# A change to a kernel

A Trainium2 kernel in raw Bass. Each change is traced through the code before it is run; then its result is given, and at the end why.

## The inputs

The reference program's inputs, by name, type and shape:

~~~text
x: float32 [8, 256, 512]
ctx_2048: float32 [8, 256, 512]
L0_xattn_ssm_kernel: float32 [32, 512]
L0_xattn_D: float32 [32]
L0_ffn_w1: float32 [2048, 512]
L0_ffn_b1: float32 [2048]
L0_ffn_w2: float32 [512, 2048]
L0_ffn_b2: float32 [512]
L1_xattn_context_lens: int32 [1]
L1_xattn_Wq: float32 [512, 512]
L1_xattn_bq: float32 [512]
L1_xattn_gq: float32 [512]
L1_xattn_Wk: float32 [512, 512]
L1_xattn_bk: float32 [512]
L1_xattn_gk: float32 [512]
L1_xattn_Wv: float32 [512, 512]
L1_xattn_bv: float32 [512]
L1_xattn_Wk_img: float32 [512, 512]
L1_xattn_bk_img: float32 [512]
L1_xattn_gk_img: float32 [512]
L1_xattn_Wv_img: float32 [512, 512]
L1_xattn_bv_img: float32 [512]
L1_xattn_Wo: float32 [512, 512]
L1_xattn_bo: float32 [512]
L1_ffn_wa: float32 [512, 16]
L1_ffn_rg: float32 [16, 512, 256]
L1_ffn_rgb: float32 [16, 256]
L1_ffn_rw1: float32 [16, 512, 256]
L1_ffn_rb1: float32 [16, 256]
L1_ffn_rw2: float32 [16, 256, 512]
L1_ffn_rb2: float32 [16, 512]
L1_ffn_sg: float32 [2, 512, 256]
L1_ffn_sgb: float32 [2, 256]
L1_ffn_sw1: float32 [2, 512, 256]
L1_ffn_sb1: float32 [2, 256]
L1_ffn_sw2: float32 [2, 256, 512]
L1_ffn_sb2: float32 [2, 512]
~~~

## The kernel

This version passes the check below. Parts that the changes do not touch are left out, as marked.

~~~python
from contextlib import ExitStack, contextmanager
import numpy as np
import concourse.bass as bass
from concourse import mybir
from concourse.alu_op_type import AluOpType as ALU
ACT = mybir.ActivationFunctionType
AX = mybir.AxisListType
F32 = mybir.dt.float32
BF16 = mybir.dt.bfloat16
I32 = mybir.dt.int32
U32 = mybir.dt.uint32
P = 128
B, S, D = 8, 256, 512
TOK = B * S
NT = TOK // P
DC = D // P
TPB = S // P
# ... lines 18 to 29 left out
        self.engine, self.sem, self.start, self.n, self.i, self.per = engine, sem, 0, 0, None, 0
    def at(self):
        return self.start + self.n if self.i is None else self.i * self.per + (self.start + self.n)
    def __call__(self, instruction, wait=True):
# ... lines 34 to 47 left out
class Kernel:
    def __init__(self, nc, ins, out, scratch, ctx):
        self.nc, self.ins, self.out, self.scratch = nc, ins, out, scratch
        sb = lambda name, shape, dt: ctx.enter_context(nc.sbuf_tensor(name, shape, dt))
        self.x = None
        self.ident = sb("ident", [P, P], F32)
        self.ident_b = sb("ident_b", [P, P], BF16)
        self.reverse = sb("reverse", [P, P], F32)
        self.ones = sb("ones", [P, P], F32)
        self.small = sb("small", [P, 8], F32)
        self.pow_half = sb("pow_half", [P, NT], F32)
        self.vectors = sb("vectors", [P, 24], F32)
        self.w1T = self.w2T = None
        self.open_semaphores, self.semaphores = ExitStack(), []
    def semaphore(self, name):
# ... lines 63 to 70 left out
def stage_constants_and_ternary_weights(k):
# ... lines 72 to 74 left out
    with ExitStack() as ctx:
        sb = lambda name, shape, dt: ctx.enter_context(nc.sbuf_tensor(name, shape, dt))
# ... lines 77 to 85 left out
        sem = k.semaphore
# ... lines 87 to 92 left out
        copied_even, dve_step = sem("w_copied_even"), sem("w_dve")
# ... lines 94 to 125 left out
        def _(pool):
# ... lines 127 to 133 left out
            for m, base, step in ((k.ident, 0, -1), (k.ident_b, 0, -1), (k.reverse, 1 - P, 1)):
                pool.affine_select(out=m[:, :], in_=m[:, :], compare_op=ALU.not_equal, fill=1.0, base=base,
                                   pattern=[[step, P]], channel_multiplier=1).then_inc(made, 1)
        @block.scalar
        def _(act):
            act.wait_ge(made, CONSTANTS)
            for wi in range(2):
# ... lines 141 to 146 left out
                act.activation(raw[wi][:, :], raw[wi][:, :], ACT.Identity, bias=k.small[:, 2:3],
                               scale=inv[:, wi:wi + 1]).then_inc(scaled, 1)
# ... lines 149 to 195 left out
def stage_transposes(k, ctxT, qT):
    nc = k.nc
    with ExitStack() as ctx:
        sb = lambda name, shape, dt: ctx.enter_context(nc.sbuf_tensor(name, shape, dt))
        c_in = [sb(f"c_in{i}", [P, D], F32) for i in range(4)]
        xn = [sb(f"xn{i}", [P, D], F32) for i in range(4)]
        stats = sb("t_stats", [P, NT, 6], F32)
# ... lines 203 to 207 left out
        sem = k.semaphore
        c_loaded = [sem(f"t_c{i}") for i in range(4)]
        c_used, transposed, evacuated = sem("t_cused"), sem("t_transposed"), sem("t_evac")
        var_ready, rstd_ready, xn_ready, dve_step = sem("t_var"), sem("t_rstd"), sem("t_xn"), sem("t_dve")
# ... lines 212 to 270 left out
        sb = lambda name, shape, dt: ctx.enter_context(nc.sbuf_tensor(name, shape, dt))
# ... lines 272 to 275 left out
        sem = k.semaphore
# ... lines 277 to 340 left out
def known(n):
    return isinstance(n, int)
# ... lines 343 to 350 left out
def stage_ffn_entry(k, outT, mean, quant, dequant, b1, b2):
    nc = k.nc
    with ExitStack() as ctx:
        sb = lambda name, shape, dt: ctx.enter_context(nc.sbuf_tensor(name, shape, dt))
        part = [sb(f"e_part{i}", [P, DC, P], F32) for i in range(4)]
        stats = sb("e_stats", [P, NT, 6], F32)
        hi, lo, var, tmp, r1 = (sb(f"e_{n}", [P, NT], F32) for n in ("hi", "lo", "var", "tmp", "r1"))
        ps = [ctx.enter_context(nc.psum_tensor(f"ps_e{i}", [P, D], F32)) for i in range(4)]
        sem = k.semaphore
        staged, transposed, added, seen, dve_step, var_ready, r_ready = (
            sem(f"e_{n}") for n in ("staged", "transposed", "added", "seen", "dve", "varr", "rr"))
        b_loaded = k.semaphore("e_bload")
# ... lines 363 to 415 left out
def stage_ffn(k, mean, quant, dequant, b1, b2):
    nc = k.nc
    with ExitStack() as ctx:
        sb = lambda name, shape, dt: ctx.enter_context(nc.sbuf_tensor(name, shape, dt))
# ... lines 420 to 426 left out
        SUM, SQUARE_SUM, NEG_MEAN, VAR, RSTD, AMAX, INV, QUANT, DEQUANT = range(9)
        sc = [sb(f"f_sc{i}", [P, 9], F32) for i in range(2)]
        col = lambda p, c: sc[p][:, c:c + 1]
        psT = ctx.enter_context(nc.psum_tensor("ps_fT", [P, DC, P], BF16))
# ... lines 431 to 433 left out
        sem = lambda name: k.semaphore(("f_" + name))
        dve_step, squared, var_ready = (sem(n) for n in ("dve", "sq", "var"))
# ... lines 436 to 443 left out
        one = lambda a, t: a[:, bass.ds(t, 1)]
# ... lines 445 to 509 left out
        def _(act):
            def copy_qaT(t, p):
                act.wait_ge(qaT_psum, t + 1)
                act.activation(qaT[p][:, :, :], psT[:, :, :], ACT.Copy).then_inc(qaT_ready, 1)
# ... lines 514 to 516 left out
            def square(t, p):
# ... lines 518 to 522 left out
                act.activation(col(p, VAR), col(p, SQUARE_SUM), ACT.Identity, scale=1.0 / FF, bias=k.small[:, 3:4]).then_inc(var_ready, 1)
            def copy_qbT(t, p):
                act.wait_ge(qbT_psum, t * 2 + 1)
                act.activation(qbT[p][:, 0:8, :], psQ[0][:, :, :], ACT.Copy).then_inc(qbT_ready[0], 1)
# ... lines 527 to 529 left out
            def scale(t, p):
                act.wait_ge(quant_ready, t + 1)
                act.activation(h[p][:, :], h[p][:, :], ACT.Identity, bias=k.small[:, 2:3],
                               scale=col(p, QUANT)).then_inc(h_scaled, 1)
# ... lines 534 to 623 left out
HEADS, HD = 16, 32
HC = P // HD
UNITS = HEADS // 2
VC = HD + 1
# ... lines 628 to 630 left out
    return bass.AP(tensor=src.tensor, offset=0, ap=[[0, P], [1, n]])
def three_products(pe, out, stationary, moving, first=True, last=True):
    for n, (a, b) in enumerate(((0, 0), (0, 1), (1, 0))):
        instruction = pe.matmul(out, stationary[a], moving[b], start=first and n == 0, stop=last and n == 2)
    return instruction
def square_sums(pe, k, out, sq):
    for t in range(TPB):
        for c in range(DC):
            last = pe.matmul(out[:, t:t + 1], sq[:, c, t * P:(t + 1) * P], k.ones[:, 0:1], start=(c == 0), stop=(c == DC - 1))
    return last
def spread_on_diagonals(dve, k, diag, r):
# ... lines 642 to 650 stand in the diff
        c_hi = [sb(f"kv_chi{i}", [P, DC, S], BF16) for i in range(2)]
        c_lo = [sb(f"kv_clo{i}", [P, DC, S], BF16) for i in range(2)]
        u = [sb(f"kv_u{i}", [P, DC, S], F32) for i in range(2)]
        sq = sb("kv_sq", [P, DC, S], F32)
        v, r = (sb(f"kv_{n}", [P, TPB], F32) for n in ("v", "r"))
        diag = sb("kv_diag", [P, TPB, P], F32)
        kn = sb("kv_kn", [P, DC, S], F32)
        k_hi = [sb(f"kv_khi{i}", [P, DC, S], BF16) for i in range(2)]
        k_lo = [sb(f"kv_klo{i}", [P, DC, S], BF16) for i in range(2)]
# ... lines 660 to 663 left out
        stats = sb("kv_stats", [P, NT, 6], F32)
        x_var, tmp = (sb(f"kv_{n}", [P, NT], F32) for n in ("xvar", "tmp"))
        psW = ctx.enter_context(nc.psum_tensor("ps_kw", [P, P], F32))
        psK = [ctx.enter_context(nc.psum_tensor(f"ps_k{i}", [P, 2, S], F32)) for i in range(2)]
        psV = [ctx.enter_context(nc.psum_tensor(f"ps_v{i}", [P, D], F32)) for i in range(2)]
        psR = ctx.enter_context(nc.psum_tensor("ps_r", [P, 2, S], F32))
        sem = lambda name: k.semaphore(("k_" + name))
        c_high, c_low, k_psum, v_psum, squared, sum_psum, var_ready, r_ready, diag_ready, r_psum = (
# ... lines 672 to 679 stand in the diff
        vtile = lambda a, b, t: a[:, bass.ds(b * 2 + t, 1), :, 0:HD]
        def stack_count(b, p):
            return b * (KEY_INCS // 2) + (2 - p) * (KEY_INCS // 2)
        def batches(engine, step, last=B - 1, beside=lambda b: None):
# ... lines 684 to 692 left out
        first = lambda b: known(b) and b == 0
        exists = lambda b: not known(b) or 0 <= b < B
        @block.gpsimd
        def _(pool):
            pool.memset(rows[:, :], 0.0).then_inc(rows_zeroed, 1)
# ... lines 698 to 711 stand in the diff
            batches(pool, step)
            pool.wait_ge(x_var_ready, 1)
            pool.tensor_tensor(x_rstd[:, :], x_var[:, :], k.pow_half[:, :], ALU.pow)
        @block.sync
# ... lines 716 to 722 stand in the diff
                sp.dma_start(raw[n % 2][:, :, :], k.ins[names[n]].rearrange("(c p) n -> p c n", p=P)).then_inc(w_loaded[n % 2], 16)
            load(0)
            load(1)
            sp.wait_ge(rows_zeroed, 1)
            for place, name in (("bk", "L1_xattn_bk_img"), ("gk", "L1_xattn_gk_img"), ("bq", "L1_xattn_bq"), ("gq", "L1_xattn_gq")):
                sp.dma_start(rows[ROWS[place]:ROWS[place] + DC, :], k.ins[name].rearrange("(c p) -> c p", p=P)).then_inc(rows_loaded, 16)
            for place, name in (("sgb", "L1_ffn_sgb"), ("sb1", "L1_ffn_sb1")):
                for e in range(2):
                    row = ROWS[place] + 2 * e
                    sp.dma_start(rows[row:row + 2, :], k.ins[name][e, :].rearrange("(c p) -> c p", p=P)).then_inc(rows_loaded, 16)
            sp.dma_start(vbias[:, :], broadcast_rows(k.ins["L1_xattn_bv_img"], D)).then_inc(b_loaded, 16)
            for n in (2, 3):
                sp.wait_ge(w_low, n - 1)
                load(n)
            for p in range(2):
                sp.sem_inc(stacked[p], KEY_INCS)
            batches(sp, step)
            for p in range(2):
                sp.wait_ge(stacked[p], (B // 2 + 1) * KEY_INCS)
        @block.scalar
        def _(act):
            def split_context(b, p):
                act.activation(c_hi[p][:, :, :], ctxT[:, :, at(b)], ACT.Copy).then_inc(c_high, 1)
# ... lines 746 to 762 left out
            def products(b, p):
                for t in range(2):
                    act.wait_ge(v_full, b * 2 + (t + 1))
                    act.activation(vtile(v_hi, b, t), heads(vf[t][:, :]), ACT.Copy).then_inc(v_high, 1)
# ... lines 767 to 769 left out
            def high(b, p):
                act.wait_ge(normed, b * DC + DC)
                act.wait_ge(stacked[p], stack_count(b, p))
                act.activation(k_hi[p][:, :, :], kn[:, :, :], ACT.Copy).then_inc(k_high, 1)
            def split_weights(n):
                act.wait_ge(w_loaded[n % 2], 16 * (n // 2 + 1))
                act.activation(split[n][:, 0, :, :], raw[n % 2][:, :, :], ACT.Copy).then_inc(w_high, 1)
# ... lines 777 to 780 left out
            act.wait_ge(vectors_ready, 1)
            batches(act, step, B, lambda b: split_weights(b + 2) if b < 2 else None)
        @block.vector
        def _(dve):
            def split_context(b, p):
                dve.wait_ge(c_high, b + 1)
                dve.tensor_tensor(c_lo[p][:, :, :], ctxT[:, :, at(b)], c_hi[p][:, :, :], ALU.subtract).then_inc(c_low, 1)
            def step(b, p):
                if exists(b - 1):
                    normalise(b - 1, 1 - p)
                if exists(b):
                    products(b, p)
                    for t in range(TPB):
                        tile = bass.ds(b * TPB + t, 1)
                        dve.bn_stats(stats[:, tile, :], k.x[:, tile, :]).then_inc(stat_done, 1)
            def products(b, p):
                for t in range(2):
# ... lines 798 to 800 left out
                    dve.tensor_tensor(vf[t][:, :], psV[t][:, :], vbias[:, :], ALU.add).then_inc(v_full, 1)
# ... lines 802 to 807 left out
                dve.tensor_scalar(v[:, :], psR[:, 0, 0:TPB], 1.0 / D, RMS_EPS, ALU.mult, ALU.add).then_inc(var_ready, 1)
                dve.wait_ge(r_ready, b + 1)
                spread_on_diagonals(dve, k, diag, r).then_inc(diag_ready, 1)
            def normalise(b, p):
# ... lines 812 to 814 left out
                for c in range(DC):
                    dve.scalar_tensor_tensor(kn[:, c, :], u[p][:, c, :], vectors[:, ROWS["gk"] + c:ROWS["gk"] + c + 1],
                                             psR[:, 1, :], ALU.mult, ALU.mult).then_inc(normed, 1)
                dve.wait_ge(k_high, b + 1)
                dve.tensor_tensor(k_lo[p][:, :, :], kn[:, :, :], k_hi[p][:, :, :], ALU.subtract).then_inc(k_low, 1)
            def split_weights(n):
                dve.wait_ge(w_high, n + 1)
                dve.tensor_tensor(split[n][:, 1, :, :], raw[n % 2][:, :, :], split[n][:, 0, :, :], ALU.subtract).then_inc(w_low, 1)
            def beside(b):
                if b < 2:
                    split_weights(b + 2)
                elif b == B - 1:
                    dve.wait_ge(stat_done, NT)
                    mean_var(link, dve, stats, x_mean[:, :], x_var[:, :], tmp[:, :], LN_EPS)
                    dve.sem_inc(x_var_ready, 1)
# ... lines 830 to 834 left out
            dve.wait_ge(rows_turned, 1)
            dve.tensor_copy(vectors[:, :], psW[:, 0:vectors.shape[1]]).then_inc(vectors_ready, 1)
            dve.wait_ge(vectors_ready, 1)
            dve.wait_ge(b_loaded, 16)
            batches(dve, step, B, beside)
        @block.tensor
        def _(pe):
            def keys(b, p):
# ... lines 843 to 851 left out
            def spread(b):
                pe.wait_ge(diag_ready, b + 1)
                pe.matmul(psR[:, 1, :], k.ones[:, :], diag[:, :, :].rearrange("p t q -> p (t q)"), start=True, stop=True)\
                  .then_inc(r_psum, 1)
            def values(b, p, t):
                if not first(b):
                    pe.wait_ge(v_full, b * 2 + (t - 1))
                elif t == 0:
                    pe.wait_ge(w_low, 2)
# ... lines 861 to 875 left out
                    values(b, p, 0)
                    values(b, p, 1)
                    sums(b)
            pe.wait_ge(rows_loaded, 16 * 8)
# ... lines 880 to 886 stand in the diff
        two = lambda name, shape, dt: [sb(f"{name}{i}", shape, dt) for i in range(2)]
        bo = sb("at_bo", [P, D], F32)
        xn = two("at_xn", [P, D], F32)
        x_hi, x_lo = sb("at_xhi", [P, DC, S], BF16), sb("at_xlo", [P, DC, S], BF16)
        qn, sq = sb("at_qn", [P, DC, S], F32), sb("at_sq", [P, DC, S], F32)
        v, r = (sb(f"at_{n}", [P, TPB], F32) for n in ("v", "r"))
        diag = sb("at_diag", [P, TPB, P], F32)
        q_hi, q_lo = sb("at_qhi", [P, DC, S], BF16), sb("at_qlo", [P, DC, S], BF16)
# ... lines 895 to 902 stand in the diff
        o = two("at_o", [P, 2, D], F32)
# ... lines 904 to 910 stand in the diff
        b_loaded, dve_step, maxes_zeroed, stat_done = (sem(n) for n in ("bl", "dve", "mz", "sd"))
        s_psum, max_read, maxes_ready, m_psum, maxT_ready, st_psum, exped, p_high, p_low, o_psum, o_read = (
            sem(n) for n in ("sp", "mr", "mx", "mp", "mt", "stp", "ex", "ph", "pl", "op", "od"))
        xn_ready, biased, xt_psum, x_high, x_low, q_psum, squared, normed, q_high, q_low = (
# ... lines 915 to 920 stand in the diff
        xtile = lambda t: k.x[:, bass.ds(t, 1), :]
        one = lambda a, t: a[:, bass.ds(t, 1)]
        in_q = lambda b, ahead: not known(b) or 0 <= b + ahead < B
        in_g = lambda b, u, off: not known(b) or 0 <= b * UNITS + u + off < B * UNITS
        G = UNITS
        def stack_count(b, p):
            return b * (STACK_INCS // 2) + (2 - p) * (STACK_INCS // 2)
        def steps(engine, step, link=None, per=0):
            for b in range(-2, 2):
                for u in range(UNITS):
                    step(b, b % 2, u)
            with (link.loop((B - 4) // 2, per) if link else engine.Fori(0, (B - 4) // 2)) as i:
                for p in range(2):
                    for u in range(UNITS):
                        step(i * 2 + (p + 2), p, u)
            for b in range(B - 2, B + 1):
                for u in range(UNITS):
                    step(b, b % 2, u)
        @block.sync
        def _(sp):
            sp.dma_start(bo[:, :], broadcast_rows(k.ins["L1_xattn_bo"], D)).then_inc(b_loaded, 16)
            def step(b, p, u):
# ... lines 943 to 953 stand in the diff
                              .then_inc(stacked[1 - p], 16)
# ... lines 955 to 961 stand in the diff
                if u == 5 and in_q(b, 2):
                    for t in range(2):
                        pool.wait_ge(xn_ready, b * 2 + (4 + t + 1))
                        pool.tensor_tensor(xtile(b * 2 + (4 + t)), xtile(b * 2 + (4 + t)), bo[:, :].unsqueeze(1), ALU.add)\
                            .then_inc(biased, 1)
# ... lines 967 to 974 stand in the diff
            steps(pool, step)
        @block.scalar
        def _(act):
            def biased_and_squared(q, c):
                act.wait_ge(q_psum, q * DC + (c + 1))
                if c == 0 and (not known(q) or q):
                    act.wait_ge(normed, q * DC)
                bias = vectors[:, ROWS["bq"] + c:ROWS["bq"] + c + 1]
                act.activation(qn[:, c, :], psP[1 - c % 2][:, 0:S], ACT.Identity, bias=bias).then_inc(squared, 1)
                act.activation(sq[:, c, :], psP[1 - c % 2][:, 0:S], ACT.Square, bias=bias).then_inc(squared, 1)
            def step(b, p, u):
# ... lines 986 to 991 stand in the diff
                        act.wait_ge(stacked[p], stack_count(b, p))
                    act.activation(q_hi[:, :, :], qn[:, :, :], ACT.Copy).then_inc(q_high, 1)
                if u == 3 and in_q(b, -1):
                    for t in range(2):
                        act.wait_ge(ot_psum, b * 2 + (t - 1))
                        act.activation(o_hi[:, :, t * P:(t + 1) * P], psP[1 - t][:, :].rearrange("p (c t) -> p c t", c=DC),
                                       ACT.Copy).then_inc(ot_high, 1)
                if u == 6 and in_q(b, 2):
                    for t in range(2):
                        act.wait_ge(xt_psum, b * 2 + (4 + t + 1))
                        act.activation(x_hi[:, :, t * P:(t + 1) * P], psP[1 - t][:, :].rearrange("p (c t) -> p c t", c=DC),
                                       ACT.Copy).then_inc(x_high, 1)
# ... lines 1004 to 1006 left out
                if in_g(b, u, 0):
                    g = b * G + u
                    act.wait_ge(st_psum, g + 1)
                    if not known(b) or g >= 2:
                        act.wait_ge(p_low, g - 1)
                    act.activation(pf[u % 2][:, :, :, :], psT[:, :, :, :], ACT.Exp, scale=SCORE_SCALE).then_inc(exped, 1)
                    act.wait_ge(exped, g + 1)
                    act.activation(ph[u % 4][:, :, :, :], pf[u % 2][:, :, :, :], ACT.Copy).then_inc(p_high, 1)
# ... lines 1015 to 1027 stand in the diff
                        dve.wait_ge(y_psum, b * 2 + (t - 1))
                        dve.wait_ge(biased, b * 2 + (t - 1))
# ... lines 1030 to 1036 stand in the diff
                        half = slice(t * P, (t + 1) * P)
                        dve.tensor_tensor(o_lo[:, :, half], psP[1 - t][:, :].rearrange("p (c t) -> p c t", c=DC),
                                          o_hi[:, :, half], ALU.subtract).then_inc(ot_low, 1)
                if u == 6 and in_q(b, 2):
                    for t in range(2):
                        dve.wait_ge(x_high, b * 2 + (4 + t + 1))
                        half = slice(t * P, (t + 1) * P)
                        dve.tensor_tensor(x_lo[:, :, half], psP[1 - t][:, :].rearrange("p (c t) -> p c t", c=DC),
                                          x_hi[:, :, half], ALU.subtract).then_inc(x_low, 1)
# ... lines 1046 to 1057 stand in the diff
                if in_g(b, u, -2):
                    dve.wait_ge(o_psum, g - 1)
                    uo = (u - 2) % UNITS
                    po = p if u >= 2 else 1 - p
                    link(dve.reciprocal(rden[:, :], psO[:, :, HD]))
                    dst = o[po][:, :, uo * 2 * HD:(uo + 1) * 2 * HD].rearrange("p q (j d) -> p j q d", j=2)
                    dve.tensor_tensor(dst, psO[:, :, 0:HD].rearrange("p (j q) d -> p j q d", j=2),
                                      rden[:, :].rearrange("p (j q) -> p j q", j=2).unsqueeze(3).broadcast_to([P, 2, 2, HD]),
                                      ALU.mult).then_inc(o_read, 1)
                if u == 0 and in_q(b, 1):
                    dve.wait_ge(sum_psum, b + 2)
                    dve.tensor_scalar(v[:, :], psP[0][:, 0:TPB], 1.0 / D, RMS_EPS, ALU.mult, ALU.add).then_inc(var_ready, 1)
                if u == 1 and in_q(b, 1):
                    dve.wait_ge(r_psum, b + 2)
                    for c in range(DC):
                        dve.scalar_tensor_tensor(qn[:, c, :], qn[:, c, :], vectors[:, ROWS["gq"] + c:ROWS["gq"] + c + 1],
                                                 psP[0][:, S:], ALU.mult, ALU.mult).then_inc(normed, 1)
                for t in range(2):
                    if u == 4 + t and in_q(b, -1):
                        dve.wait_ge(y_added, b * 2 + (t - 1))
                        dve.bn_stats(stats[:, bass.ds(b * 2 + (t - 2), 1), :], xtile(b * 2 + (t - 2))).then_inc(stat_done, 1)
                if u == 4 and in_q(b, 2):
                    for t in range(2):
                        tile = b * 2 + (4 + t)
                        if not known(b) or b + 2 >= 1:
# ... lines 1083 to 1089 stand in the diff
                if u == 0:
                    pe.wait_ge(stacked[p], stack_count(b, p))
                    pe.wait_ge(k_loaded[p], b * 8 + 8 * (2 - p))
                if not known(g) or g:
                    pe.wait_ge(max_read, g)
# ... lines 1095 to 1109 stand in the diff
                if not known(g) or g:
                    pe.wait_ge(o_read, g)
                for j in range(2):
                    for q in range(2):
                        cols = slice(q * P, (q + 1) * P)
                        for n, (pr, vv) in enumerate(((ph, v_hi), (ph, v_lo), (pl, v_hi))):
                            for kc in range(2):
                                last = pe.matmul(psO[:, 2 * j + q, :], pr[u % 4][:, j, kc, cols],
                                                 vv[:, bass.ds(b * 2 + kc, 1), 2 * u + j, :].rearrange("p o d -> p (o d)"),
                                                 start=(n == 0 and kc == 0), stop=(n == 2 and kc == 1))
                last.then_inc(o_psum, 1)
            def transposed_scores(b, p, u, g):
                pe.wait_ge(maxT_ready, g + 1)
                if not known(g) or g:
                    pe.wait_ge(exped, g)
# ... lines 1125 to 1134 stand in the diff
                    pe.wait_ge(x_high, q * 2 + 2)
                    pe.wait_ge(x_low, q * 2 + 1)
                if c >= 2:
                    pe.wait_ge(squared, q * (2 * DC) + 2 * (c - 1))
# ... lines 1139 to 1147 left out
            def step(b, p, u):
                g = b * G + u
                if in_g(b, u, 0):
                    transposed_scores(b, p, u, g)
                if in_g(b, u, 2):
# ... lines 1153 to 1159 stand in the diff
                        if not known(b) or b >= 1:
                            pe.wait_ge(y_added, b * 2 + (t - 1))
                        for c in range(DC):
                            last = pe.transpose(psP[1 - t][:, c * P:(c + 1) * P], xn[t][:, c * P:(c + 1) * P], k.ident[:, :])
# ... lines 1164 to 1170 left out
                if u == 1 and in_q(b, 1):
                    pe.wait_ge(diag_ready, b + 2)
                    pe.matmul(psP[0][:, S:], k.ones[:, :], diag[:, :, :].rearrange("p t q -> p (t q)"), start=True, stop=True)\
                      .then_inc(r_psum, 1)
                if u == 2 and in_q(b, -1):
                    pe.wait_ge(o_read, b * G)
# ... lines 1177 to 1182 left out
                for t in range(2):
                    if u == 3 + t and in_q(b, -1):
                        pe.wait_ge(ot_low, b * 2 + (t - 1))
                        for c in range(DC):
                            last = three_products(pe, psP[1 - t][:, :], [a[:, c, t * P:(t + 1) * P] for a in (o_hi, o_lo)],
                                                  [ow[:, s, c, :] for s in range(2)], c == 0, c == DC - 1)
                        last.then_inc(y_psum, 1)
                if u == 6 and in_q(b, 2):
                    queries(b + 2, 0)
                    queries(b + 2, 1)
# ... lines 1193 to 1198 stand in the diff
FE = 256
F2 = FE // P
CHUNK = 256
ST = CHUNK // P
CH = TOK // CHUNK
BLK = 128
NBLK = (2 * TOK + E_N * (BLK - 1)) // BLK
# ... lines 1206 to 1209 left out
def stage_router(k, stats, xaff, sgu, sd, sel, gu_bias, down_bias, shared_bias):
    nc = k.nc
    with ExitStack() as ctx:
        sb = lambda name, shape, dt: ctx.enter_context(nc.sbuf_tensor(name, shape, dt))
        two = lambda name, shape, dt: [sb(f"{name}{i}", shape, dt) for i in range(2)]
# ... lines 1215 to 1226 left out
        w_loaded, w_high = [k.semaphore(f"r_w{i}") for i in range(6)], k.semaphore("r_whi")
# ... lines 1228 to 1230 left out
        sem = lambda name: k.semaphore(("r_" + name))
        wa_loaded, dve_step, var_ready, rstd_ready, xn_ready, added, x_psum, xT_ready, x_high, x_low, logits, exped = (
            sem(n) for n in ("wa", "dve", "var", "rstd", "xn", "add", "xp", "xT", "xh", "xl", "log", "ex"))
        bias_zeroed, bias_loaded, bias_high, x_stored = (sem(n) for n in ("bz", "bl", "bh", "xst"))
# ... lines 1235 to 1283 left out
        def _(dve):
# ... lines 1285 to 1288 left out
            link(dve.tensor_copy(sel[:, :, :], marks[:, :].unsqueeze(2).broadcast_to([P, E_N, P])), wait=False)
            dve.wait_ge(rstd_ready, 1)
            def normalise(t, p):
# ... lines 1292 to 1295 left out
                scale = (mean[:, bass.ds(t, 1)], rstd[:, bass.ds(t, 1)], ALU.subtract, ALU.mult)
                dve.tensor_scalar(xn[p][:, :], row(k.x, t), *scale).then_inc(xn_ready, 1)
            def split(t, p, q):
                dve.wait_ge(rows_high, t + 1)
                dve.tensor_tensor(rows[q][:, 1, :], xn[p][:, :], rows[q][:, 0, :], ALU.subtract).then_inc(rows_low, 1)
                dve.wait_ge(x_high, t + 1)
                dve.tensor_tensor(turned[q][:, 1, :, :], xT[p][:, :, :], turned[q][:, 0, :, :], ALU.subtract).then_inc(x_low, 1)
# ... lines 1303 to 1320 left out
            for n in range(6):
                dve.wait_ge(w_high, n + 1)
# ... lines 1323 to 1372 left out
def stage_route_and_shared(k, xaff, sgu, sd, shared_bias, W, expert, token, target, weight):
    nc = k.nc
    with ExitStack() as ctx:
        sb = lambda name, shape, dt: ctx.enter_context(nc.sbuf_tensor(name, shape, dt))
        two = lambda name, shape, dt: [sb(f"{name}{i}", shape, dt) for i in range(2)]
# ... lines 1378 to 1383 left out
        both = sb("s_both", [P, NT, E_N], F32)
        before = sb("s_before", [P, P], F32)
# ... lines 1386 to 1397 left out
        ones = sb("s_ones", [P, P], BF16)
# ... lines 1399 to 1408 left out
        sem = lambda name: k.semaphore(("s_" + name))
        consts, both_ready, counted, dve_step, slots_ready, scattered = (sem(n) for n in ("co", "bo", "ct", "dve", "sl", "sc"))
# ... lines 1411 to 1460 left out
        def _(pool):
# ... lines 1462 to 1466 left out
            pool.affine_select(out=before[:, :], in_=k.ones[:, :], compare_op=ALU.is_gt, fill=0.0, base=0,
                               pattern=[[1, P]], channel_multiplier=-1).then_inc(consts, 1)
# ... lines 1469 to 1646 left out
def stage_experts(k, W, sel, gu_bias, down_bias, expert, token, target, weight):
    nc = k.nc
    with ExitStack() as ctx:
        sb = lambda name, shape, dt: ctx.enter_context(nc.sbuf_tensor(name, shape, dt))
        two = lambda name, shape, dt: [sb(f"{name}{i}", shape, dt) for i in range(2)]
# ... lines 1652 to 1661 left out
        sem = lambda name: k.semaphore(("e_" + name))
        rows_loaded, raw_loaded, stored = ([sem(f"{n}{i}") for i in range(2)] for n in ("rl", "wl", "st"))
        x_psum, x_high, x_low, u_psum, gelu_done, y_full, yT_psum, y_high, y_low, d_psum, out_ready, w_high, w_low = (
# ... lines 1665 to 1669 left out
        def steps(engine, step):
            for n in range(-2, 3):
                step(n, n % 2)
            with engine.Fori(0, (NBLK - 5) // 2) as i:
                for p in range(2):
                    step(i * 2 + (p + 3), 1 - p)
            for n in range(3 + (NBLK - 5) // 2 * 2, NBLK + 3):
                step(n, n % 2)
# ... lines 1678 to 1751 left out
        def _(dve):
# ... lines 1753 to 1755 left out
            def down_weights(j, p):
                dve.wait_ge(w_high, j + 1)
                dve.tensor_tensor(w2[p][:, 1, :], raw[p][:, :], w2[p][:, 0, :], ALU.subtract).then_inc(w_low, 1)
# ... lines 1759 to 1763 left out
            def gate(j, p):
                dve.wait_ge(gelu_done, j + 1)
                dve.tensor_tensor(y[p][:, :], psU[p][:, FE:], y[p][:, :], ALU.mult).then_inc(y_full, 1)
# ... lines 1767 to 1777 left out
        def _(pe):
            def turn(j, p):
                pe.wait_ge(rows_loaded[p], half(j, p, 16) + 16)
# ... lines 1781 to 1807 left out
            def down(j, p, e):
                pe.wait_ge(y_low, j + 1)
                pe.wait_ge(w_low, j + 1)
# ... lines 1811 to 1832 left out
def stage_combine(k, out):
    nc = k.nc
    with ExitStack() as ctx:
        sb = lambda name, shape, dt: ctx.enter_context(nc.sbuf_tensor(name, shape, dt))
# ... lines 1837 to 1839 left out
        sem = lambda name: k.semaphore(("m_" + name))
# ... lines 1841 to 1870 left out
def build(nc, ins, out, scratch):
    with ExitStack() as ctx:
        k = Kernel(nc, ins, out, scratch, ctx)
        left = lambda stack, name, shape, dt: stack.enter_context(nc.sbuf_tensor(name, shape, dt))
        residual = ExitStack()
        k.x = residual.enter_context(nc.sbuf_tensor("x_res", [P, NT, D], F32, side="right"))
        stats = left(ctx, "stats", [P, NT, 6], F32)
        with ExitStack() as attention:
            with ExitStack() as context:
                ctxT = context.enter_context(nc.sbuf_tensor("ctxT", [P, DC, TOK], F32, side="right"))
# ... lines 1881 to 1894 left out
                    stage_ffn(k, mean, quant, dequant, b1, b2)
                k.retire_semaphores()
                ks = scratch["keys"]
                v_hi = left(attention, "v_hi", [P, NT, HEADS, VC], BF16)
# ... lines 1899 to 1912 stand in the diff
            weight = left(moe, "weight", [P, NBLK], F32)
            one_hot = left(moe, "one_hot", [P, E_N, P], BF16)
            gu_bias, down_bias = (left(moe, n, [P, D], BF16) for n in ("gu_bias", "down_bias"))
            with ExitStack() as shared:
                shared_bias = left(shared, "shared_bias", [P, D], BF16)
                xaff = left(shared, "xaff", [P, NT, E_N], F32)
                sgu = left(shared, "sgu", [P, 2, SH_N, 2, DC * FE], BF16)
                sd = left(shared, "sd", [P, 2, SH_N, F2 * D], BF16)
# ... lines 1921 to 1923 left out
                stage_route_and_shared(k, xaff, sgu, sd, shared_bias, W, expert, token, target, weight)
            stage_experts(k, W, one_hot, gu_bias, down_bias, expert, token, target, weight)
        stage_combine(k, out)
# ... lines 1927 to 1933 stand in the diff
               "slots": nc.dram_tensor("slot_table", [NBLK * BLK, 2], F32, kind="Internal").ap(),
               "results": nc.dram_tensor("expert_results", [2 * TOK + NBLK * BLK, D], F32, kind="Internal").ap()}
    build(nc, ins, out, scratch)
# ... lines 1937 to 1953 left out
~~~

## The check

Each version is built for the chip and then run in the instruction-level simulator with its race detector on. The run must end, and the outputs must be finite and agree with the reference within bounds. A version can fail by a data race, a semaphore race, a deadlock, NaN or inf, wrong values, a read of memory that it has not written, or a refusal by the build. The simulator fills memory that was never written with NaN and refuses most reads of bytes that still belong to an earlier tile.

## Change 1, to the kernel above

~~~diff
--- before.py
+++ after.py
@@ -642,9 +642,11 @@
     for t in range(TPB):
         last = dve.tensor_scalar(diag[:, t, :], k.ident[:, :], r[:, t:t + 1], None, ALU.mult)
     return last
-KEY_INCS = 16 * 4
-STACK_INCS = 16 * HC * 4
-def stage_keys_values(k, ctxT, kw, vw, qw, ow, vectors, vbias, ks, v_hi, v_lo, x_mean, x_rstd, sel):
+PARTS = 3
+STACK = PARTS * HD
+KEY_INCS = 16 * PARTS
+STACK_INCS = 16 * HC * PARTS
+def stage_keys_values(k, ctxT, kw, vw, qw, ow, vectors, vbias, ks, v_hi, v_lo, x_mean, x_rstd):
     nc = k.nc
     with ExitStack() as ctx:
         sb = lambda name, shape, dt: ctx.enter_context(nc.sbuf_tensor(name, shape, dt))
@@ -672,8 +674,8 @@
             sem(n) for n in ("ch", "cl", "kp", "vp", "sq", "sp", "vr", "rr", "di", "rp"))
         normed, k_high, k_low, v_full, v_high = (sem(n) for n in ("norm", "kh", "kl", "vf", "vh"))
         stacked, w_loaded = [sem("st0"), sem("st1")], [sem("wl0"), sem("wl1")]
-        w_high, w_low, rows_zeroed, rows_loaded, rows_turned, vectors_ready, dve_step, b_loaded, stat_done, x_var_ready, sel_set = (
-            sem(n) for n in ("wh", "wlo", "rz", "rl", "rt", "ve", "dve", "bl", "sd", "xv", "sel"))
+        w_high, w_low, rows_zeroed, rows_loaded, rows_turned, vectors_ready, dve_step, b_loaded, stat_done, x_var_ready = (
+            sem(n) for n in ("wh", "wlo", "rz", "rl", "rt", "ve", "dve", "bl", "sd", "xv"))
         block = ctx.enter_context(nc.Block())
         at = lambda b: bass.ds(b * S, S)
         heads = lambda a: a.rearrange("p (o h d) -> p o h d", o=1, d=HD)
@@ -698,14 +700,6 @@
             k.clear_retired(pool)
             pool.memset(v_hi[:, :, :, HD:], 1.0)
             pool.memset(v_lo[:, :, :, HD:], 0.0)
-            pool.memset(sel[:, :, :], 1.0).then_inc(sel_set, 1)
-            for j in range(2):
-                pool.wait_ge(sel_set, 1 + 2 * j)
-                pool.affine_select(out=sel[:, j, :], in_=sel[:, j, :], compare_op=ALU.is_ge, fill=0.0,
-                                   base=-2 * j, pattern=[[0, P]], channel_multiplier=1).then_inc(sel_set, 1)
-                pool.wait_ge(sel_set, 2 + 2 * j)
-                pool.affine_select(out=sel[:, j, :], in_=sel[:, j, :], compare_op=ALU.is_ge, fill=0.0,
-                                   base=2 * j + 1, pattern=[[0, P]], channel_multiplier=-1).then_inc(sel_set, 1)
             def step(b, p):
                 pool.wait_ge(var_ready, b + 1)
                 pool.tensor_tensor(r[:, :], v[:, :], k.pow_half[:, 0:TPB], ALU.pow).then_inc(r_ready, 1)
@@ -716,7 +710,7 @@
         def _(sp):
             def step(b, p):
                 sp.wait_ge(k_low, b + 1)
-                for j, part in enumerate((k_hi[p], k_lo[p]) * 2):
+                for j, part in enumerate((k_hi[p], k_lo[p], k_hi[p])):
                     rows = ks[bass.ds(b, 1), j * HD:(j + 1) * HD, :, :, :].rearrange("o d h c s -> (o h) d (c s)")
                     sp.dma_start(rows, part[:, :, :].rearrange("p c s -> p (c s)")).then_inc(stacked[p], 16)
             def load(n):
@@ -880,7 +874,7 @@
             pe.transpose(psW[:, :], rows[:, :], k.ident[:, :]).then_inc(rows_turned, 1)
             pe.wait_ge(w_low, 1)
             batches(pe, step, B)
-def stage_attention(k, ks, v_hi, v_lo, qw, ow, vectors, x_mean, x_rstd, sel, stats):
+def stage_attention(k, ks, v_hi, v_lo, qw, ow, vectors, x_mean, x_rstd, stats):
     nc = k.nc
     with ExitStack() as ctx:
         sb = lambda name, shape, dt: ctx.enter_context(nc.sbuf_tensor(name, shape, dt))
@@ -895,8 +889,7 @@
         qs = two("at_qs", [P, HC, DC, S], BF16)
         kb = two("at_kb", [P, HC, DC, S], BF16)
         negmax = two("at_negmax", [P, 4], F32)
-        maxes = sb("at_maxes", [P, 2, P], BF16)
-        maxT = sb("at_maxT", [P, 2, P], BF16)
+        maxes = two("at_maxes", [P, 2, 2, P], BF16)
         pf = two("at_pf", [P, 2, 2, S], F32)
         ph, pl = ([sb(f"at_{n}{i}", [P, 2, 2, S], BF16) for i in range(4)] for n in ("ph", "pl"))
         rden = sb("at_rden", [P, 4], F32)
@@ -904,7 +897,7 @@
         o_hi, o_lo = sb("at_ohi", [P, DC, S], BF16), sb("at_olo", [P, DC, S], BF16)
         psS = ctx.enter_context(nc.psum_tensor("ps_s", [P, 2, 2, S], F32))
         psT = ctx.enter_context(nc.psum_tensor("ps_st", [P, 2, 2, S], F32))
-        psM = ctx.enter_context(nc.psum_tensor("ps_m", [P, 2, P], BF16))
+        psM = ctx.enter_context(nc.psum_tensor("ps_m", [P, 2, 2, P], BF16))
         psO = ctx.enter_context(nc.psum_tensor("ps_o", [P, 4, VC], F32))
         psP = [ctx.enter_context(nc.psum_tensor(f"ps_p{i}", [P, D], F32)) for i in range(2)]
         sem = lambda name: k.semaphore(("at_" + name))
@@ -915,6 +908,7 @@
             sem(n) for n in ("xn", "bi", "xtp", "xh", "xl", "qp", "sq", "no", "qh", "ql"))
         sum_psum, var_ready, r_ready, diag_ready, r_psum = (sem(n) for n in ("sup", "var", "rr", "di", "rp"))
         ot_psum, ot_high, ot_low, y_psum, y_added = (sem(n) for n in ("otp", "oth", "otl", "yp", "ya"))
+        maxes_high, ones_set = sem("mxh"), sem("os")
         stacked = [sem("st0"), sem("st1")]
         k_loaded = [sem("kl0"), sem("kl1")]
         block = ctx.enter_context(nc.Block())
@@ -943,11 +937,11 @@
                 if u == 2 and in_q(b, 1):
                     if not known(b) or b >= 1:
                         sp.wait_ge(st_psum, b * G)
-                    sp.dma_start(kb[1 - p][:, :, :, :], ks[bass.ds(b + 1, 1), :, :, :, :].rearrange("o p h c s -> (o p) h c s"))\
+                    sp.dma_start(kb[1 - p][0:STACK, :, :, :], ks[bass.ds(b + 1, 1), :, :, :, :].rearrange("o p h c s -> (o p) h c s"))\
                       .then_inc(k_loaded[1 - p], 16)
                 if u == 3 and in_q(b, 1):
-                    for j, part in enumerate((q_hi, q_hi, q_lo, q_lo)):
-                        if j % 2 == 0:
+                    for j, part in enumerate((q_hi, q_hi, q_lo)):
+                        if j != 1:
                             sp.wait_ge((q_high, q_low)[j // 2], b + 2)
                         for h in range(HC):
                             sp.dma_start(qs[1 - p][j * HD:(j + 1) * HD, h, :, :], part[h * HD:(h + 1) * HD, :, :])\
@@ -955,7 +949,8 @@
             steps(sp, step)
         @block.gpsimd
         def _(pool):
-            pool.memset(maxes[:, :, :], 0.0).then_inc(maxes_zeroed, 1)
+            for m in maxes:
+                pool.memset(m[:, :, :, :], 0.0).then_inc(maxes_zeroed, 1)
             k.clear_retired(pool)
             pool.wait_ge(b_loaded, 16)
             def step(b, p, u):
@@ -967,8 +962,17 @@
                 if u == 0 and in_q(b, 1):
                     pool.wait_ge(var_ready, b + 2)
                     pool.tensor_tensor(r[:, :], v[:, :], k.pow_half[:, 0:TPB], ALU.pow).then_inc(r_ready, 1)
+                g = b * G + u
+                if in_g(b, u, 2):
+                    m = negmax[u % 2][:, :].rearrange("p (j q) -> p q j", j=2)
+                    hi, lo = (maxes[u % 2][:, :, :, STACK + n] for n in range(2))
+                    pool.wait_ge(max_read, g + 3)
+                    if not known(b) or g >= 0:
+                        pool.wait_ge(m_psum, g + 1)
+                    pool.tensor_tensor(hi, m, k.ones[:, 0:4].rearrange("p (q j) -> p q j", j=2), ALU.mult).then_inc(maxes_high, 1)
+                    pool.wait_ge(maxes_high, g + 3)
+                    pool.tensor_tensor(lo, m, hi, ALU.subtract).then_inc(maxes_ready, 1)
                 if in_g(b, u, 0):
-                    g = b * G + u
                     pool.wait_ge(p_high, g + 1)
                     pool.tensor_tensor(pl[u % 4][:, :, :, :], pf[u % 2][:, :, :, :], ph[u % 4][:, :, :, :], ALU.subtract)\
                         .then_inc(p_low, 1)
@@ -986,6 +990,11 @@
                 if u == 0 and in_q(b, 1):
                     biased_and_squared(b + 1, 2)
                     biased_and_squared(b + 1, 3)
+                if u == 1 and in_q(b, 1):
+                    act.wait_ge(r_ready, b + 2)
+                    for t in range(TPB):
+                        last = act.activation(diag[:, t, :], k.ident[:, :], ACT.Copy, scale=r[:, t:t + 1])
+                    last.then_inc(diag_ready, 1)
                 if u == 2 and in_q(b, 1):
                     act.wait_ge(normed, b * DC + 2 * DC)
                     if not known(b) or b + 1 >= 1:
@@ -1015,13 +1024,14 @@
             steps(act, step)
         @block.vector
         def _(dve):
+            for a in kb:
+                dve.memset(a[STACK:, :, :, :], 0.0).then_inc(ones_set, 1)
+            dve.wait_ge(ones_set, 2)
+            for a in kb:
+                dve.memset(a[STACK:STACK + 2, :, :, :], 1.0).then_inc(ones_set, 1)
             link = Link(dve, dve_step)
-            dve.wait_ge(maxes_zeroed, 1)
             def step(b, p, u):
                 g = b * G + u
-                if u == 1 and in_q(b, 1):
-                    dve.wait_ge(r_ready, b + 2)
-                    spread_on_diagonals(dve, k, diag, r).then_inc(diag_ready, 1)
                 for t in range(2):
                     if u == 4 + t and in_q(b, -1):
                         tile = b * 2 + (t - 2)
@@ -1030,7 +1040,9 @@
                         dve.tensor_tensor(xtile(tile), xtile(tile), psP[1 - t][:, :].unsqueeze(1), ALU.add).then_inc(y_added, 1)
                 if in_g(b, u, 1):
                     dve.wait_ge(m_psum, g + 2)
-                    dve.tensor_copy(maxT[:, :, :], psM[:, :, :]).then_inc(maxT_ready, 1)
+                    nu, np_ = (u + 1, p) if u + 1 < UNITS else (0, 1 - p)
+                    dve.tensor_copy(qs[np_][STACK:, 2 * (nu % 2):2 * (nu % 2) + 2, nu // 2, :],
+                                    psM[STACK:, :, :, :].rearrange("p j q t -> p j (q t)")).then_inc(maxT_ready, 1)
                 if u == 3 and in_q(b, -1):
                     for t in range(2):
                         dve.wait_ge(ot_high, b * 2 + (t - 1))
@@ -1046,12 +1058,10 @@
                 if in_g(b, u, 2):
                     n = u % 2
                     dve.wait_ge(s_psum, g + 3)
+                    if not known(b) or g >= 0:
+                        dve.wait_ge(maxes_ready, g + 1)
                     dve.tensor_reduce(negmax[n][:, :].rearrange("p (j q) -> p j q", j=2), psS[:, :, :, :], AX.X, ALU.max,
                                       negate=True).then_inc(max_read, 1)
-                    dve.wait_ge(max_read, g + 3)
-                    m = negmax[n][:, :].rearrange("p (j q) -> p q j", j=2)
-                    link(dve.tensor_copy(maxes[:, :, 0:4:2], m))
-                    dve.tensor_tensor(maxes[:, :, 1:4:2], m, maxes[:, :, 0:4:2], ALU.subtract).then_inc(maxes_ready, 1)
                 if u == 2 and in_q(b, 1):
                     dve.wait_ge(q_high, b + 2)
                     dve.tensor_tensor(q_lo[:, :, :], qn[:, :, :], q_hi[:, :, :], ALU.subtract).then_inc(q_low, 1)
@@ -1083,7 +1093,7 @@
                             dve.wait_ge(xt_psum, tile - 1)
                         dve.tensor_scalar(xn[t][:, :], xtile(tile), one(x_mean, tile), one(x_rstd, tile),
                                           ALU.subtract, ALU.mult).then_inc(xn_ready, 1)
-            steps(dve, step, link, 2 * (8 * 2))
+            steps(dve, step, link, 2 * 8)
         @block.tensor
         def _(pe):
             def scores(b, p, u, g):
@@ -1095,15 +1105,16 @@
                 c, h0 = u // 2, 2 * (u % 2)
                 for j in range(2):
                     for q in range(2):
-                        last = pe.matmul(psS[:, j, q, :], qs[p][:, h0 + j, c, q * P:(q + 1) * P], kb[p][:, h0 + j, c, :],
-                                         start=True, stop=True)
+                        last = pe.matmul(psS[:, j, q, :], qs[p][0:STACK, h0 + j, c, q * P:(q + 1) * P],
+                                         kb[p][0:STACK, h0 + j, c, :], start=True, stop=True)
                 last.then_inc(s_psum, 1)
-            def turn_maxes(g):
+            def turn_maxes(g, p):
                 pe.wait_ge(maxes_ready, g + 1)
                 if not known(g) or g:
                     pe.wait_ge(maxT_ready, g)
-                for q in range(2):
-                    last = pe.transpose(psM[:, q, :], maxes[:, q, :], k.ident_b[:, :])
+                for j in range(2):
+                    for q in range(2):
+                        last = pe.transpose(psM[:, j, q, :], maxes[p][:, q, j, :], k.ident_b[:, :])
                 last.then_inc(m_psum, 1)
             def values(b, u, g):
                 pe.wait_ge(p_low, g + 1)
@@ -1125,10 +1136,8 @@
                 c, h0 = u // 2, 2 * (u % 2)
                 for j in range(2):
                     for kc in range(2):
-                        pe.matmul(psT[:, j, kc, :], kb[p][:, h0 + j, c, kc * P:(kc + 1) * P], qs[p][:, h0 + j, c, :],
-                                  start=True, stop=False)
-                        last = pe.matmul(psT[:, j, kc, :], sel[:, j, :], maxT[:, :, :].rearrange("p q t -> p (q t)"),
-                                         start=False, stop=True)
+                        last = pe.matmul(psT[:, j, kc, :], kb[p][:, h0 + j, c, kc * P:(kc + 1) * P], qs[p][:, h0 + j, c, :],
+                                         start=True, stop=True)
                 last.then_inc(st_psum, 1)
             def queries(q, c):
                 if c == 0:
@@ -1153,7 +1162,7 @@
                     nb, np_, nu = (b, p, u + 2) if u + 2 < UNITS else (b + 1, 1 - p, u + 2 - UNITS)
                     scores(nb, np_, nu, g + 2)
                 if in_g(b, u, 1):
-                    turn_maxes(g + 1)
+                    turn_maxes(g + 1, (u + 1) % 2)
                 if u == 5 and in_q(b, 2):
                     for t in range(2):
                         pe.wait_ge(xn_ready, b * 2 + (4 + t + 1))
@@ -1193,6 +1202,7 @@
                 if u == 7 and in_q(b, 2):
                     queries(b + 2, 2)
                     queries(b + 2, 3)
+            pe.wait_ge(ones_set, 4)
             steps(pe, step)
 E_N = 16
 SH_N = 2
@@ -1899,14 +1909,13 @@
                 v_lo = left(attention, "v_lo", [P, NT, HEADS, VC], BF16)
                 qw, ow = (left(attention, n, [P, 2, DC, D], BF16) for n in ("qw", "ow"))
                 x_mean, x_rstd = (left(attention, n, [P, NT], F32) for n in ("x_mean", "x_rstd"))
-                sel = left(attention, "sel", [P, 2, P], BF16)
                 with ExitStack() as kv:
                     kw, vw = (left(kv, n, [P, 2, DC, D], BF16) for n in ("kw", "vw"))
                     vbias = left(kv, "vbias", [P, D], F32)
-                    stage_keys_values(k, ctxT, kw, vw, qw, ow, k.vectors, vbias, ks, v_hi, v_lo, x_mean, x_rstd, sel)
+                    stage_keys_values(k, ctxT, kw, vw, qw, ow, k.vectors, vbias, ks, v_hi, v_lo, x_mean, x_rstd)
                     k.retired_stack.close()
             k.retire_semaphores()
-            stage_attention(k, ks, v_hi, v_lo, qw, ow, k.vectors, x_mean, x_rstd, sel, stats)
+            stage_attention(k, ks, v_hi, v_lo, qw, ow, k.vectors, x_mean, x_rstd, stats)
             k.retired_stack.close()
         with ExitStack() as moe:
             expert, token, target = (left(moe, n, [P, NBLK], U32) for n in ("expert", "token", "target"))
@@ -1927,7 +1936,7 @@
         k.open_semaphores.close()
 def program(nc, ins, out):
     scratch = {"taps": nc.dram_tensor("taps_padded", [H0, PAD + D], F32, kind="Internal").ap(),
-               "keys": nc.dram_tensor("keys_stacked", [B, P, HC, DC, S], BF16, kind="Internal").ap(),
+               "keys": nc.dram_tensor("keys_stacked", [B, STACK, HC, DC, S], BF16, kind="Internal").ap(),
                "rows": nc.dram_tensor("token_rows", [TOK, 2 * D], BF16, kind="Internal").ap(),
                "turned": nc.dram_tensor("turned_tiles", [NT, P, 2 * DC * P], BF16, kind="Internal").ap(),
                "mid": nc.dram_tensor("mid_rows", [TOK, D], F32, kind="Internal").ap(),
~~~

### Trace

1. Inventory, in diff order.
- `PARTS = 3`, `STACK = 96`, `KEY_INCS = 48`, `STACK_INCS = 192`; `sel` leaves the key stage with its fills and `sel_set`.
- The key store writes three 32-row parts.
- In attention, `maxes` becomes two [P,2,2,P] bf16 buffers, `maxT` goes, `psM` grows to [P,2,2,P], and `maxes_high` and `ones_set` are new.
- The `kb` load fills rows 0:96, and the `qs` stack has three parts.
- Pool zeroes both `maxes` and takes over the hi/lo split; ACT takes over `diag`.
- DVE fills `kb` rows 96 and up, copies `psM` rows 96: into `qs`, drops the split and `wait_ge(maxes_zeroed, 1)`, and uses link count `2 * 8`.
- PE contracts 96 rows in `scores`, makes four transposes, uses one matmul per `psT` block, and waits `ones_set >= 4`.
- `keys` in DRAM gets 96 rows.

2. Are the counts consistent? Key stores add 3*16 = 48 per batch. `stack_count` gives 48 for b=0,p=0, met by the preset `sem_inc(stacked[p], KEY_INCS)`; for b=1,p=1 it gives 24+24 = 48, and for b=2 it gives 96. In attention, 3 parts * 4 h * 16 = 192; b=0 gives 192, b=1 gives 96+96 = 192, b=2 gives 384. These agree.

3. Is the three-part product right? Keys stack (hi, lo, hi) and queries (hi, hi, lo), so the sum is hi*hi + lo*hi + hi*lo; only lo*lo is lost. The waits use `(q_high, q_low)[j // 2]` at j=0 and j=2, so q_lo is ready before its DMA. Part 1 reuses q_hi, already waited for.

4. Do the maxima land in the right place? Pool writes `maxes[u % 2][t, q, j, 96+n]`. The transpose gives `psM[96+n, j, q, t]`. DVE copies [32, 2, 256] into `qs[np_][96:, 2*(nu%2):+2, nu//2, :]`, exactly the h0 and c that `transposed_scores` uses for unit g+1. At u=7, nu=0 and np_=1-p, which is the next batch. `kb` rows 96 and 97 hold 1.0 and 98:128 hold 0, so the one 128-row matmul adds hi+lo. Rows 98: of `psM` are transposed zeros, so no NaN enters.

5. Are all 128 rows written before the first read? `kb[96:]` is set under `ones_set`: two zero fills, a wait for 2, two one fills; PE waits for 4. Rows 0:96 come with `k_loaded`, `qs` rows 0:96 with `stacked`, and rows 96: with `maxT_ready`. `scores` reads only `0:STACK`, so it does not touch rows that are still unwritten in `qs`.

6. Reuse of `qs` rows 96:. The slice for unit g+1 was last read by the transposed scores of unit g-15. DVE waits `m_psum >= g+2`, raised by a later PE instruction; the Trainium skill, under TensorE, states that MATMULs start and complete in program order. PE reading unit g meanwhile uses other columns. The DMA into `qs` covers partitions 0:96 only, disjoint from DVE's.

7. The two `maxes` and `negmax` buffers. At g=-2 (b=-1,u=6) unit 0 uses buffer 0; Pool waits `max_read >= 1`. `turn_maxes(0, (7+1)%2 = 0)` at g=-1 reads buffer 0 after `maxes_ready >= 1`. At g=0 Pool rewrites buffer 0 for unit 2 only after `m_psum >= 1`, and DVE rewrites `negmax[0]` only after `maxes_ready >= 1`. Mid-loop the same offsets hold symbolically. Hi to lo on Pool is a read after write, covered by `pool.wait_ge(maxes_high, g + 3)`.

8. What replaces the removed `dve.wait_ge(maxes_zeroed, 1)`? Nothing waits for that semaphore in the printed lines. The memset and the first hi write are both on Pool. The Trainium skill's GPSIMD page says a core starts instruction N+1 when it finishes its share of N, and warns only of partitions that another core wrote. Here each core rewrites its own 16 partitions, so the value is right. PE sees the zeros through `maxes_ready`, raised by a later Pool instruction on the same cores. Whether the detector accepts this same-engine write-after-write without a wait for `maxes_zeroed` is not shown; the `kb` fills do have a wait between them. `clear_retired` and `b_loaded` lie between, the former with its body left out. This is an open risk.

9. `diag` on ACT. `r_ready >= b+2` precedes both activations; the last raises `diag_ready`, and ACT is strict FIFO. Could `diag` still be read by PE? `r` depends on `var_ready`, which depends on `sum_psum`, raised by PE after the former spread. Could Pool overwrite `r` early? The next `var_ready` follows DVE's `r_psum` wait, which follows this `diag_ready`. The scale operand is a [P,1] fp32 column, a form ScalarE takes; `Copy` with a pointer scale is new among the printed lines, though the Trainium skill lists per-partition scale as an ordinary ACTIVATE operand.

10. Deadlock? At step g, PE does transposed(g), needing the maxT copy from DVE step g-1; scores(g+2), needing `max_read` g+2 from step g-1; then turn(g+1), needing `maxes_ready` g+2 from Pool step g-1. DVE step g then copies (turn(g+1)) and reduces (scores(g+2)). Pool step g waits for that reduce, and for p_high from ACT step g, which needs only transposed(g). At u=0 Pool's `r` waits for DVE's var_ready, late in step u=0; DVE gets there from PE step u=0 work. At u=1 ACT waits for that `r` before its exp; PE's spread in the same step waits for ACT, whose predecessors are complete. Every edge goes back to an earlier step or earlier place, so no cycle appears.

11. DVE links. The removed copy used one link per unit; only the reciprocal remains, so 2 parities * 8 = 16 matches `2 * 8`.

12. Space and banks. `psM` takes 1024 bytes, within one 2 KiB bank, with a single reader ordered by `m_psum` and `maxT_ready`. SBUF grows by 1024 bytes and loses the 512 of `sel`; the printed attention tensors sum near 181 KB, far below the limit. DVE accesses start at partition 96 in both `qs` and `psM`, a quadrant boundary. Pool's operands are all SBUF, so its ban on PSUM is respected.

13. Weighing. No certain fault appears. The riskiest new access is Pool's hi write over the memset bytes of `maxes`, closed in value by Pool's per-core order but by no wait for `maxes_zeroed`; a race report there is the main alternative. The `qs` row write is closed by `dve.wait_ge(m_psum, g + 2)`. The forecast is a pass with moderate confidence.

Verdict before the run: it passes the check (chance of passing: 67 in 100).

### Result

The version passed the check. It also gave the right result on a Trainium2 chip.

## Why change 1 passed

A near version failed with a data race:

~~~text
RaceCondition: Serialization hazard (Pool instruction with Q7 core 6 writing SBUF partitions 96-111 then Pool instruction with Q7 core 0 writing SBUF partitions 96-111): the earlier instruction is Pool instruction #320 and engine Pool is only synchronized with Pool instructions through #318 when the current instruction issues; two Q7 cores both reading, or both writing, the same 16 SBUF partitions at the same time can corrupt data and hang the Pool engine (seen on trn2 hardware). Make the Pool engine wait for the earlier instruction's completion before it issues the current one.
Earlier instruction:
[cut]
~~~

From that version to this one:

~~~diff
--- before.py
+++ after.py
@@ -952,9 +952,4 @@
             for m in maxes:
                 pool.memset(m[:, :, :, :], 0.0).then_inc(maxes_zeroed, 1)
-            for a in kb:
-                pool.memset(a[STACK:, :, :, :], 0.0).then_inc(maxes_zeroed, 1)
-            pool.wait_ge(maxes_zeroed, 4)
-            for a in kb:
-                pool.memset(a[STACK:STACK + 2, :, :, :], 1.0).then_inc(ones_set, 1)
             k.clear_retired(pool)
             pool.wait_ge(b_loaded, 16)
@@ -1030,4 +1025,9 @@
         @block.vector
         def _(dve):
+            for a in kb:
+                dve.memset(a[STACK:, :, :, :], 0.0).then_inc(ones_set, 1)
+            dve.wait_ge(ones_set, 2)
+            for a in kb:
+                dve.memset(a[STACK:STACK + 2, :, :, :], 1.0).then_inc(ones_set, 1)
             link = Link(dve, dve_step)
             def step(b, p, u):
@@ -1203,5 +1203,5 @@
                     queries(b + 2, 2)
                     queries(b + 2, 3)
-            pe.wait_ge(ones_set, 2)
+            pe.wait_ge(ones_set, 4)
             steps(pe, step)
 E_N = 16
~~~

The place most easily broken is the new constant rows of `kb`, partitions 96 to 127. Here VectorE writes them: `dve.memset(a[STACK:, :, :, :], 0.0).then_inc(ones_set, 1)`, with a wait for 2 before the ones and `pe.wait_ge(ones_set, 4)` before PE reads.

The near version ran those fills on Pool, straight after the `maxes` memsets. A `maxes` memset starts at partition 0, so core 6 writes 96-111. A fill of `a[STACK:]` starts at 96, so core 0 writes 96-111. The message names exactly those two cores and says that Pool was synchronized only through #318 when #320 mattered. By the printed order the pair is a `maxes` memset, likely the second, and a `kb` zero fill; the message's listing of the two instructions is cut. The near version's `pool.wait_ge(maxes_zeroed, 4)` came after the zero fills, too late for that pair.

The deciding rule comes from the message: two Q7 cores writing the same 16 partitions need a completion wait between their instructions, even for different tensors. That cores are counted from the operand's start partition is a settled fact.

The Pool accesses printed in the passing attention stage all start at partition 0, so the `maxes` memset and the later hi write meet on the same core for each partition.

The trace in hindsight. The forecast was right. One step is inexact: step 10 says that ACT step g "needs only transposed(g)", but before its exp ACT also runs `act.wait_ge(p_low, g - 1)`, raised by Pool at step g-2. That edge goes back to an earlier step, so the finding of no cycle stands. Step 8 decided the forecast: it noted that nothing waits for `maxes_zeroed`, and closed the memset and hi write by "each core rewrites its own 16 partitions", which holds because both operands start at partition 0.

The detector accepted that pair without a wait for `maxes_zeroed` in the printed lines, but the pair is not without a wait: Pool waits for `max_read`, which comes behind Pool's own later `r_ready` through `diag_ready` and `r_psum`. The doubt in step 8 partly rested on the left-out body of `clear_retired`. The pass also settles step 9's `Copy` with a per-partition scale.

Steps 5 and 12 counted the `kb` fills and saw VectorE starting at partition 96, but did not ask why these fills are not on Pool, where the start partition would change the core mapping. The recounts hold: 48 and 192 increments, four for `ones_set`, 16 links, 1024 bytes added and 512 removed.

To carry over. When a change adds Pool instructions on a partition slice, map each operand's Q7 cores from its own start partition and look for unwaited Pool instructions, neighbouring or not, where another core also reads, or also writes, the same 16 partitions, even in another tensor.
